# A change to a kernel

A Trainium2 kernel in raw Bass for eight cores. Each change is traced through the code before it is run; then its result is given, and at the end why.

## The inputs

From the reference program:

~~~python
kernel_name = 'mk_recurrent_d1_jaxref_r8_af2b8f'
~~~

The reference program's inputs, by name, type and shape, before any split over the cores:

~~~text
L0_attn_hidden_states: float32 [2, 512, 256]
L0_attn_Wq: float32 [256, 2048]
L0_attn_Wk: float32 [256, 2048]
L0_attn_Wv: float32 [256, 2048]
L0_attn_conv_q_w: float32 [2048, 4]
L0_attn_conv_k_w: float32 [2048, 4]
L0_attn_conv_v_w: float32 [2048, 4]
L0_attn_A_log: float32 [1, 1, 16, 1]
L0_attn_Wfa: float32 [256, 128]
L0_attn_Wfb: float32 [128, 2048]
L0_attn_dt_bias: float32 [2048]
L0_attn_Wb: float32 [256, 16]
L0_attn_Wga: float32 [256, 128]
L0_attn_Wgb: float32 [128, 2048]
L0_attn_o_norm_w: float32 [128]
L0_attn_Wo: float32 [2048, 256]
L0_ffn_gate_w: float32 [64, 256]
L0_ffn_gu_w: float32 [64, 128, 256]
L0_ffn_dp_w: float32 [64, 256, 64]
L0_ffn_sh_gate_w: float32 [64, 256]
L0_ffn_sh_up_w: float32 [64, 256]
L0_ffn_sh_down_w: float32 [256, 64]
L0_ffn_sh_gate1_w: float32 [1, 256]
~~~

## The kernel

This version passes the check below. Parts that the changes do not touch are left out, as marked.

~~~python
from contextlib import ExitStack
import numpy as np
import concourse.bass as bass
from concourse import mybir
F32 = mybir.dt.float32
U32 = mybir.dt.uint32
ACT = mybir.ActivationFunctionType
ALU = mybir.AluOpType
AX_X = mybir.AxisListType.X
CORES = 8
P = 128
BATCH, SEQ, HID = 2, 512, 256
HEADS, D = 16, 128
KT = HID // P
CH = 128
NC = SEQ // CH
HALF = CH // 2
LEV = 7
TILE = 32
TAIL = SEQ // (CORES // BATCH)
T0 = SEQ - TAIL
EXT = SEQ + TAIL
HEXT = EXT // 2
TAPS = 4
QW = TAIL + TAPS - 1
EXPERTS, INNER = 64, 64
PAIRS = EXPERTS // 2
PPU = PAIRS // HEADS
WPC = 8 * P + 3 * TAPS
NORM_EPS, LN_EPS = 1e-6, 1e-5
SMALL = 2.0 ** -7
NEG_BIG = -3.0e38
TOT_AT = [0] + [sum(EXT >> n for n in range(1, l)) for l in range(1, LEV + 1)]
NCONST = NC * P + P + 8 + 2 * HEADS + 1
assert TAIL == CH == P and PPU * HEADS == PAIRS
def build(nc, x_in, wproj, wout, wab, wrouter, wshared, wsh_down, wgu, wdown, consts_in, masks,
          beta_dram, route_dram, out):
    with ExitStack() as ctx:
        def sb(name, *shape, dt=F32):
            return ctx.enter_context(nc.sbuf_tensor(name, [shape[0], *shape[1:]], dt))
        def ps(name):
            return ctx.enter_context(nc.psum_tensor(name, [P, 512], F32))
        def sem(name):
            return ctx.enter_context(nc.semaphore(name))
        consts = sb("const_sb", P, NCONST)
        ident4 = consts[:, 0:NC * P]
        ident = consts[:, 0:P]
        ones = consts[:, NC * P:(NC + 1) * P]
        BI = (NC + 1) * P
# ... lines 50 to 68 left out
        def ring(name, n, cols, dt=F32):
            t = sb(name, P, n, cols, dt=dt)
            return lambda u: t[:, u % n, :]
        relz, ez, lz, hz = [ring(n, 2, SEQ) for n in ("relz", "ez", "lz", "hz")]
        small = ring("small", 2, SEQ)
        E = ring("E", 2, EXT)
# ... lines 75 to 79 left out
        tot = ring("tot", 3, EXT)
        Bt_all = sb("Bt", P, 2, LEV - 2, SEQ)
        Pt_all = sb("Pt", P, 3, TAIL)
        def Bt(u, l):
            return Bt_all[:, u % 2, l - 2, :]
        def Pt(u):
            return Pt_all[:, u % 3, :]
        Tt = ring("Tt", 3, SEQ)
        T = ring("T", 2, SEQ)
        W = ring("W", 2, SEQ)
# ... lines 90 to 93 left out
        R, U, S = [ring(n, 4, P) for n in ("R", "U", "S")]
        osq, ogw, orn, osc = [sb(n, P, TAIL) for n in ("osq", "ogw", "orn", "osc")]
        sg = ring("sg", 2, PPU * TAIL)
        FB = [ps("FB0"), ps("FB1"), ps("FB2")]
        LV = [ps("LV0"), ps("LV1")]
        IA, CHB, ACC = ps("IA"), ps("CHB"), ps("ACC")
        bank_w, bank_t = IA[:, 0:SEQ // 2], IA[:, SEQ // 2:SEQ]
        ch_r, ch_u, ch_s, ch_o = [CHB[:, n * P:(n + 1) * P] for n in range(4)]
        acc_f, acc_s = ACC[:, 0:HID], ACC[:, HID:2 * HID]
        steps = """project_g abs_z relu_z exp_z log_z square_z small_z poly_z select_z decay_z exp_g copy_e
# ... lines 104 to 107 left out
            inv_first diag_p turn_k copy_k
            out out_square out_gate out_norm out_log out_rsqrt out_scale out_project""".split()
        steps += [f"{n}{l}" for n in ("keys", "queries") for l in range(1, LEV + 1)]
        steps += [f"{n}{l}" for n in ("inv_w", "copy_w", "inv_t") for l in range(2, LEV)]
# ... lines 112 to 115 left out
        def series(name, parts):
            counted = sem(name)
            for n, part in enumerate(parts):
                done[f"{name}{part}"] = counted
                place[f"{name}{part}"] = (len(parts), n)
# ... lines 121 to 132 left out
        def after(eng, step, u):
            u = min(u, HEADS - 1)
            if u >= 0:
                per, n = place[step]
                eng.wait_ge(done[step], u * per + n + 1)
        d_x, d_const, d_mask, d_wab, d_pw = [sem(n) for n in ("d_x", "d_const", "d_mask", "d_wab", "d_pw")]
        d_beta, d_route, d_wbc, d_out = [sem(n) for n in ("d_beta", "d_route", "d_wbc", "d_out")]
        d_wp, d_bb, d_gu, d_dw, d_wo = [[sem(f"{n}{i}") for i in range(2)] for n in ("d_wp", "d_bb", "d_gu", "d_dw", "d_wo")]
        pro_v, pro_a, pro_p, pro_g = [sem(n) for n in ("pro_v", "pro_a", "pro_p", "pro_g")]
        end_v, end_a = sem("end_v"), sem("end_a")
        def loaded(eng, slots, u):
            eng.wait_ge(slots[u % 2], 16 * (u // 2 + 1))
        def run(step, u, *part):
            if 0 <= u < HEADS:
                step(u, *part)
        def halves(ap, s):
            return ap.rearrange("p (n two s) -> p n two s", two=2, s=s)
        def first(ap, s):
            return halves(ap, s)[:, :, 0, :]
        def second(ap, s):
            return halves(ap, s)[:, :, 1, :]
        def split(ap, s):
            return ap.rearrange("p (n s) -> p n s", s=s)
        def blocks(s):
            return [(2 * n * s, n * s) for n in range(HALF // s)]
        def chunk(ap, c):
            return ap[:, c * CH:(c + 1) * CH]
        def weight(u, n):
            return wpc[:, u % 2, n * P:(n + 1) * P]
        def tap_of(u, n, j):
            at = 8 * P + n * TAPS + j
            return wpc[:, u % 2, at:at + 1]
        def totals(u, l):
            if l == 0:
                return E(u)
            return tot(u)[:, TOT_AT[l]:TOT_AT[l] + (EXT >> l)]
# ... lines 169 to 179 left out
        sh_silu = xn[0:INNER, 1, 128:256]
        sh_hidden = pro[0:INNER, 0:TAIL]
        beta_sb = xn[0:HEADS, 2:4, :].rearrange("p a b -> p (a b)")
        stat = pro[:, 1192:1280]
        neg_mean, var, rstd = [stat[:, NC * n:NC * (n + 1)] for n in range(3)]
        top8, rsum, shg = stat[:, 16:24], stat[:, 24:25], stat[:, 25:26]
        sqx = Bt_all[:, 0, 0:2, :].rearrange("p a b -> p (a b)").rearrange("p (c h) -> p c h", c=NC)
        block = ctx.enter_context(nc.Block())
        @block.sync
        def _(sp):
            sp.dma_start(xw[:, :, :], x_in.rearrange("(t p) h -> p t h", p=P)).then_inc(d_x, 16)
            sp.dma_start(consts[:, :], consts_in).then_inc(d_const, 16)
            sp.dma_start(wab_sb, wab).then_inc(d_wab, 16)
            def load_projections(u):
                for step in ("project_g", "project_k", "project_v", "project_q", "conv_k3", "conv_v3", "conv_q3"):
                    after(sp, step, u - 2)
                sp.dma_start(wpc[:, u % 2, :], wproj[u * P:(u + 1) * P, :]).then_inc(d_wp[u % 2], 16)
            def load_beta(u):
                after(sp, "beta_k", u - 2)
                sp.dma_start(bb[:, u % 2, :], beta_dram[u:u + 1, :].to_broadcast([P, SEQ])).then_inc(d_bb[u % 2], 16)
            def load_gate_up(u):
                after(sp, "expert_up", u - 2)
                after(sp, "expert_gate", u - 2)
                sp.dma_start(gu[:, u % 2, :, :, :, :].rearrange("p a k g c -> p (a k g c)"),
                             wgu[u * P:(u + 1) * P, :]).then_inc(d_gu[u % 2], 16)
            def load_down(u):
                after(sp, "expert_down", u - 2)
                sp.dma_start(dw[:, u % 2, :, :].rearrange("p a h -> p (a h)"),
                             wdown[u * P:(u + 1) * P, :]).then_inc(d_dw[u % 2], 16)
            def load_out(u):
                after(sp, "out_project", u - 2)
                sp.dma_start(wo[:, u % 2, :], wout[u * P:(u + 1) * P, :]).then_inc(d_wo[u % 2], 16)
            load_projections(0)
            sp.dma_start(wsh_sb, wshared).then_inc(d_pw, 16)
            sp.dma_start(wr_sb, wrouter).then_inc(d_pw, 16)
            sp.dma_start(wsd_sb, wsh_down).then_inc(d_pw, 16)
            load_gate_up(0)
            sp.dma_start(mask[:, :, :], masks).then_inc(d_mask, 16)
            load_projections(1)
            load_down(0)
            sp.wait_ge(pro_a, PA_ROUTE)
            sp.dma_start(route_dram, route_t).then_inc(d_route, 16)
            sp.wait_ge(pro_a, PA_BETA)
            sp.dma_start(beta_dram, beta_sb).then_inc(d_beta, 16)
            sp.wait_ge(d_beta, 16)
            load_beta(0)
            sp.wait_ge(d_route, 16)
            for e in range(2):
                sp.dma_start(wbc[e * INNER:(e + 1) * INNER, :, :],
                             route_dram.rearrange("(n e) t -> e n t", e=2)[e:e + 1].to_broadcast([INNER, PAIRS, TAIL]))\
                    .then_inc(d_wbc, 16)
            load_beta(1)
            load_gate_up(1)
            load_down(1)
            load_out(0)
            load_out(1)
            for i in range(2, HEADS + 3):
                if 2 <= i < HEADS:
                    load_projections(i)
                if 2 <= i - 2 < HEADS:
                    load_down(i - 2)
                if 2 <= i - 1 < HEADS:
                    load_beta(i - 1)
                if 2 <= i < HEADS:
                    load_gate_up(i)
                if 2 <= i - 3 < HEADS:
                    load_out(i - 3)
            sp.wait_ge(end_v, END_OUT)
            sp.dma_start(out, xn[:, 3, :]).then_inc(d_out, 16)
            sp.wait_ge(d_out, 16)
        @block.tensor
        def _(pe):
            mm = pe.matmul
            def project_g(u):
                loaded(pe, d_wp, u)
                after(pe, "log_k", u - 1)
                mm(FB[0][:, :], weight(u, 6), fa[:, :], start=True, stop=True).then_inc(done["project_g"], 1)
            def project_k(u, k):
                if k == 0:
                    loaded(pe, d_wp, u)
                    after(pe, "log_q", u - 1)
                m = mm(FB[1][:, :], weight(u, 2 + k), xT[:, k, :], start=k == 0, stop=k == KT - 1)
                if k == KT - 1:
                    m.then_inc(done["project_k"], 1)
            def project_v(u, k):
                if k == 0:
                    loaded(pe, d_wp, u)
                    after(pe, "conv_q3", u - 1)
                m = mm(FB[2][:, :], weight(u, 4 + k), xT[:, k, :], start=k == 0, stop=k == KT - 1)
                if k == KT - 1:
                    m.then_inc(done["project_v"], 1)
            def project_q(u):
                loaded(pe, d_wp, u)
                after(pe, "copy_v", u - 1)
                after(pe, "conv_v3", u)
                for k in range(KT):
                    mm(FB[2][:, 0:QW], weight(u, k), xT[:, k, SEQ - QW:SEQ], start=k == 0, stop=k == KT - 1)
                mm(FB[2][:, 2 * P:2 * P + TAIL], weight(u, 7), ga[:, :], start=True, stop=True)\
                    .then_inc(done["project_q"], 1)
            def norm_k(u):
                after(pe, "square_k", u)
                after(pe, "expert_hidden", u)
                mm(FB[0][:, :], ones, sq_k(u), start=True, stop=True).then_inc(done["norm_k"], 1)
            def norm_q(u):
                after(pe, "square_q", u)
                after(pe, "conv_k3", u)
                mm(FB[1][:, 0:TAIL], ones, sq_q(u), start=True, stop=True).then_inc(done["norm_q"], 1)
            def level(u, l):
                s = 1 << l
                bank = LV[(0, 1, 0, 0, 0, 0, 1)[l]]
                if l == 0:
                    after(pe, "pair", u)
                elif l == 1:
                    after(pe, "fold", u)
                    after(pe, "fold_copy", u)
                else:
                    after(pe, f"keys{l}", u)
                    after(pe, f"queries{l}", u)
                if l == 0:
                    after(pe, "keep5", u - 1)
                elif l == 1:
                    after(pe, "keep6", u - 1)
                elif l == 2:
                    after(pe, "keep0", u)
                    after(pe, "inv_first", u)
                    after(pe, "diag_p", u)
                    after(pe, "fold_mul1", u)
                elif l == 3:
                    after(pe, "keep2", u)
                elif l == 4:
                    after(pe, "keep3", u)
                elif l == 5:
                    after(pe, "keep4", u)
                elif l == 6:
                    after(pe, "keep1", u)
                    after(pe, "inv1", u)
                if l == 0:
                    mm(bank[:, 0:HEXT + TAIL], ones, pairs(u), start=True, stop=True).then_inc(done["level0"], 1)
                    return
                if l == 1:
                    for c in range(NC):
                        mm(bank[:, c * HALF:(c + 1) * HALF], chunk(Kf(u), c), Qf(u)[:, c * HALF:(c + 1) * HALF],
                           start=True, stop=True)
                    mm(split(bank[:, SEQ // 2:HEXT], s), Ks(u)[:, T0:SEQ], second(KpQ(u)[:, SEQ:EXT], s),
                       start=True, stop=True).then_inc(done["level1"], 1)
                    return
                for c in range(NC):
                    n = 1 if c < NC - 1 else 2
                    to = split(bank[:, c * HALF:(c + n) * HALF], s)
                    q = second(KpQ(u)[:, c * CH:(c + n) * CH], s)
                    if s < TILE:
                        m = mm(to, chunk(Ks(u), c), q, start=True, stop=True)
                        continue
                    for b, (at, _) in enumerate(blocks(s)):
                        m = mm(to[at:at + s, b::HALF // s, :], chunk(Ks(u), c)[:, at:at + s], q[:, b::HALF // s, :],
                               start=True, stop=True)
                m.then_inc(done[f"level{l}"], 1)
            def turn_half(u):
                after(pe, f"inv{LEV - 2}", u)
                after(pe, "copy_k", u)
                half = slice(0, HALF)
                for c in range(NC):
                    m = pe.transpose(chunk(FB[0], c)[half, half], chunk(Tt(u), c)[half, half], ident[half, half])
                m.then_inc(done["turn_half"], 1)
            def inv_w(u, l):
                s = 1 << l
                after(pe, f"keep{l}", u)
                after(pe, f"turn_t{l - 1}" if l < LEV - 1 else "copy_half", u)
                if l == 2:
                    after(pe, "inv6", u - 1)
                elif l == 3:
                    after(pe, "inv2", u)
                elif l == 4:
                    after(pe, "inv3", u)
                elif l == 5:
                    after(pe, "inv4", u)
                elif l == 6:
                    after(pe, "inv5", u)
                for c in range(NC):
                    if s < TILE:
                        m = mm(split(bank_w[:, c * HALF:(c + 1) * HALF], s), chunk(Bt(u, l), c),
                               first(chunk(T(u), c), s), start=True, stop=True)
                        continue
                    for at, to in blocks(s):
                        fst, snd = slice(at, at + s), slice(at + s, at + 2 * s)
                        m = mm(bank_w[snd, c * HALF + to:c * HALF + to + s], chunk(Bt(u, l), c)[fst, snd],
                               chunk(T(u), c)[fst, fst], start=True, stop=True)
                m.then_inc(done[f"inv_w{l}"], 1)
            def inv_t(u, l):
                s = 1 << l
                after(pe, f"copy_w{l}", u)
                if l == 2:
                    after(pe, "copy_w2", u)
                elif l == 3:
                    after(pe, "copy_w3", u)
                elif l == 4:
                    after(pe, "copy_w4", u)
                elif l == 5:
                    after(pe, "copy_w5", u)
                elif l == 6:
                    after(pe, "copy_w6", u)
                for c in range(NC):
                    if s < TILE:
                        m = mm(split(bank_t[:, c * HALF:(c + 1) * HALF], s), chunk(W(u), c),
                               second(chunk(Tt(u), c), s), start=True, stop=True)
                        continue
                    for at, to in blocks(s):
                        fst, snd = slice(at, at + s), slice(at + s, at + 2 * s)
                        m = mm(bank_t[fst, c * HALF + to:c * HALF + to + s], chunk(W(u), c)[snd, fst],
                               chunk(Tt(u), c)[snd, snd], start=True, stop=True)
                m.then_inc(done[f"inv_t{l}"], 1)
            def turn_v(u):
                after(pe, "silu_v", u)
                after(pe, "conv_v3", u + 1)
                after(pe, "conv_q3", u)
                for c in range(NC):
                    m = pe.transpose(chunk(FB[2], c), chunk(act_v(u), c), ident)
                m.then_inc(done["turn_v"], 1)
            def turn_k(u):
                after(pe, f"keys{LEV}", u)
                after(pe, "abs_z", u + 2)
                after(pe, "relu_z", u + 2)
                after(pe, "log_k", u + 1)
                after(pe, "copy_half", u - 1)
                for c in range(NC - 1):
                    m = pe.transpose(chunk(FB[0], c), chunk(Ks(u), c), ident)
                m.then_inc(done["turn_k"], 1)
            def old(u, c):
                after(pe, f"state{c - 1}", u)
                after(pe, f"queries{LEV}", u)
                if c == 1:
                    after(pe, "state0", u)
                elif c == 2:
                    after(pe, "state1", u)
                elif c == 3:
                    after(pe, "state2", u)
                mm(ch_r, chunk(KpQ(u), c), S(2 * u + c % 2), start=True, stop=True).then_inc(done[f"old{c}"], 1)
            def solve(u, c):
                if c == 0:
                    after(pe, f"inv{LEV - 1}", u)
                    after(pe, "copy_v", u)
                else:
                    after(pe, f"right{c}", u)
                if c == 0:
                    after(pe, "out_log", u - 1)
                elif c == 1:
                    after(pe, "right1", u)
                elif c == 2:
                    after(pe, "right2", u)
                elif c == 3:
                    after(pe, "right3", u)
                mm(ch_u, chunk(Tt(u), c), R(2 * u + c % 2) if c else chunk(vT(u), 0), start=True, stop=True)\
                    .then_inc(done[f"solve{c}"], 1)
            def grow(u, c):
                after(pe, f"copy_u{c}", u)
                after(pe, "copy_k", u)
                if c == 0:
                    after(pe, "copy_u0", u)
                elif c == 1:
                    after(pe, "copy_u1", u)
                elif c == 2:
                    after(pe, "copy_u2", u)
                mm(ch_s, chunk(ksT(u), c), U(2 * u + c % 2), start=True, stop=True).then_inc(done[f"grow{c}"], 1)
            def read_out(u):
                c = NC - 1
                after(pe, f"copy_u{c}", u)
                after(pe, "diag_p", u)
                after(pe, f"keep{LEV - 1}", u)
                after(pe, "copy_u3", u)
                mm(ch_o, S(2 * u + c % 2), KpQ(u)[:, SEQ:EXT], start=True, stop=False)
                mm(ch_o, U(2 * u + c % 2), Pt(u), start=False, stop=True).then_inc(done["out"], 1)
            def out_norm(u):
                after(pe, "out_square", u)
                after(pe, "out_gate", u)
                mm(ch_r, ones, osq[:, :], start=True, stop=True).then_inc(done["out_norm"], 1)
            def out_project(u):
                after(pe, "out_scale", u)
                loaded(pe, d_wo, u)
                mm(acc_s, osc[:, :], wo[:, u % 2, :], start=False, stop=u == HEADS - 1).then_inc(done["out_project"], 1)
            def expert_gate_up(u, g):
                if g == 0:
                    loaded(pe, d_gu, u)
                    after(pe, "copy_half", u - 2)
                    after(pe, "abs_z", u)
                    after(pe, "relu_z", u)
                for a in range(PPU):
                    for k in range(KT):
                        m = mm(FB[0][:, (g * PPU + a) * TAIL:(g * PPU + a + 1) * TAIL], gu[:, u % 2, a, k, g, :],
                               xT[:, k, T0:SEQ], start=k == 0, stop=k == KT - 1)
                m.then_inc(done[("expert_gate", "expert_up")[g]], 1)
            def expert_down(u):
                loaded(pe, d_dw, u)
                after(pe, "expert_weigh", u)
                for a in range(PPU):
                    m = mm(acc_f, sg(u)[:, a * TAIL:(a + 1) * TAIL], dw[:, u % 2, a, :], start=False,
                           stop=False)
                m.then_inc(done["expert_down"], 1)
            pe.wait_ge(d_const, 16)
            for h in range(2):
                pe.wait_ge(pro_v, PV_XN + 2 * h)
                for k in range(KT):
                    for t in range(2):
                        m = pe.transpose(LV[h][:, (2 * k + t) * P:(2 * k + t + 1) * P],
                                         xn[:, 2 * h + t, k * P:(k + 1) * P], ident)
                m.then_inc(pro_p, 1)
            pe.wait_ge(d_wab, 16)
            pe.wait_ge(pro_a, PA_XT)
            pe.wait_ge(pro_v, PV_XT)
            for k in range(KT):
                m = mm(FB[0][:, :], wab_sb[:, k, 0:P], xT[:, k, :], start=k == 0, stop=k == KT - 1)
            m.then_inc(pro_p, 1)
            for k in range(KT):
                m = mm(FB[1][:, 0:TAIL], wab_sb[:, k, P:2 * P], xT[:, k, T0:SEQ], start=k == 0, stop=k == KT - 1)
            m.then_inc(pro_p, 1)
            pe.wait_ge(d_pw, 48)
            for k in range(KT):
                m = mm(CHB[:, 0:EXPERTS + 1], xT[:, k, T0:SEQ], wr_sb[:, k, :], start=k == 0, stop=k == KT - 1)
            m.then_inc(pro_p, 1)
            for g in range(2):
                for k in range(KT):
                    m = mm(LV[0][0:INNER, g * TAIL:(g + 1) * TAIL], wsh_sb[:, k, g * INNER:(g + 1) * INNER],
                           xT[:, k, T0:SEQ], start=k == 0, stop=k == KT - 1)
            m.then_inc(pro_p, 1)
            def finish_prologue():
                for k in range(KT):
                    m = mm(IA[0:HEADS, :], wsh_sb[:, k, P:P + HEADS], xT[:, k, :], start=k == 0, stop=k == KT - 1)
                m.then_inc(pro_p, 1)
                pe.wait_ge(pro_g, 1)
                mm(ACC[:, :], W(0)[:, 0:P], ident4, start=True, stop=False)
                pe.wait_ge(pro_v, PV_SH)
                pe.transpose(CHB[0:EXPERTS, P:P + TAIL], routed, ident)
                mm(CHB[:, 2 * P:2 * P + HID], sh_hidden, wsd_sb, start=True, stop=True).then_inc(pro_p, 1)
            pe.wait_ge(pro_a, PA_GA)
            for i in range(HEADS + 4):
                if i == 1:
                    finish_prologue()
                if i == 2:
                    pe.wait_ge(pro_a, PA_ROUTE)
                    pe.wait_ge(pro_v, PV_END)
                run(expert_gate_up, i - 1, 0)
                run(inv_w, i - 3, 6)
                run(level, i - 2, 2)
                run(inv_t, i - 3, 6)
                run(expert_gate_up, i - 1, 1)
                run(out_project, i - 4)
                run(inv_w, i - 2, 2)
                run(solve, i - 3, 0)
                run(level, i - 2, 3)
                run(grow, i - 3, 0)
                run(inv_t, i - 2, 2)
                run(project_v, i, 0)
                run(expert_down, i - 2)
                run(old, i - 3, 1)
                run(level, i - 2, 4)
                run(solve, i - 3, 1)
                run(inv_w, i - 2, 3)
                run(project_v, i, 1)
                run(grow, i - 3, 1)
                run(inv_t, i - 2, 3)
                run(norm_q, i - 1)
                run(old, i - 3, 2)
                run(norm_k, i - 1)
                run(level, i - 2, 5)
                run(solve, i - 3, 2)
                run(inv_w, i - 2, 4)
                run(project_g, i)
                run(grow, i - 3, 2)
                run(inv_t, i - 2, 4)
                run(level, i - 2, 6)
                run(project_k, i, 0)
                run(old, i - 3, 3)
                run(project_k, i, 1)
                run(inv_w, i - 2, 5)
                run(solve, i - 3, 3)
                run(level, i - 1, 0)
                run(turn_k, i - 2)
                run(inv_t, i - 2, 5)
                run(read_out, i - 3)
                run(turn_v, i - 1)
                run(level, i - 1, 1)
                run(turn_half, i - 2)
                run(project_q, i)
                run(out_norm, i - 3)
        @block.vector
        def _(ve):
            stt, ts, tt = ve.scalar_tensor_tensor, ve.tensor_scalar, ve.tensor_tensor
            def poly_z(u):
                after(ve, "square_z", u)
                stt(hz(u), hz(u), 13.0 / 16, ez(u), ALU.add, ALU.mult).then_inc(done["poly_z"], 1)
            def copy_e(u):
                after(ve, "exp_g", u)
                after(ve, "queries1", u - 2)
                ve.tensor_copy(E(u)[:, SEQ:EXT], E(u)[:, T0:SEQ]).then_inc(done["copy_e"], 1)
            def select_z(u):
                after(ve, "poly_z", u)
                after(ve, "small_z", u)
                after(ve, "log_z", u)
                ve.copy_predicated(lz(u), small(u).bitcast(U32), hz(u)).then_inc(done["select_z"], 1)
            def decay_z(u):
                after(ve, "select_z", u)
                after(ve, "relu_z", u)
                stt(lz(u), lz(u), neg_exp_a[:, u:u + 1], relz(u), ALU.mult, ALU.subtract)\
                    .then_inc(done["decay_z"], 1)
            def conv_k(u, j):
                if j == 1:
                    after(ve, "tap_k", u)
                else:
                    after(ve, f"conv_k{j - 1}", u)
                stt(act_k(u)[:, j:SEQ], FB[1][:, 0:SEQ - j], tap_of(u, 1, TAPS - 1 - j), act_k(u)[:, j:SEQ],
                    ALU.mult, ALU.add).then_inc(done[f"conv_k{j}"], 1)
            def conv_v(u, j):
                if j == 1:
                    after(ve, "tap_v", u)
                else:
                    after(ve, f"conv_v{j - 1}", u)
                stt(act_v(u)[:, j:SEQ], FB[2][:, 0:SEQ - j], tap_of(u, 2, TAPS - 1 - j), act_v(u)[:, j:SEQ],
                    ALU.mult, ALU.add).then_inc(done[f"conv_v{j}"], 1)
            def conv_q(u, j):
                if j == 1:
                    after(ve, "tap_q", u)
                    after(ve, "gate_copy", u)
                else:
                    after(ve, f"conv_q{j - 1}", u)
                stt(act_q(u), FB[2][:, TAPS - 1 - j:QW - j], tap_of(u, 0, TAPS - 1 - j), act_q(u),
                    ALU.mult, ALU.add).then_inc(done[f"conv_q{j}"], 1)
            def unit_k(u):
                after(ve, "rsqrt_k", u)
                after(ve, "silu_k", u)
                after(ve, "beta_k", u - 2)
                tt(kn(u), act_k(u), rn_k(u), ALU.mult).then_inc(done["unit_k"], 1)
            def unit_q(u):
                after(ve, "rsqrt_q", u)
                after(ve, "silu_q", u)
                after(ve, "level0", u - 2)
                tt(qn(u), act_q(u), rn_q(u), ALU.mult).then_inc(done["unit_q"], 1)
            def decay_k(u):
                after(ve, "unit_k", u)
                after(ve, "exp_g", u)
                after(ve, f"old{NC - 1}", u - 3)
                after(ve, f"level{LEV - 1}", u - 3)
                stt(KpQ(u)[:, 0:SEQ], kn(u), -1.0, E(u)[:, 0:SEQ], ALU.mult, ALU.mult).then_inc(done["decay_k"], 1)
            def decay_q(u):
                after(ve, "unit_q", u)
                after(ve, "exp_g", u)
                after(ve, "out", u - 3)
                tt(KpQ(u)[:, SEQ:EXT], qn(u), E(u)[:, T0:SEQ], ALU.mult).then_inc(done["decay_q"], 1)
            def queries(u, l):
                s = 1 << (l - 1)
                after(ve, f"level{l - 1}" if l > 1 else "pair", u)
                if l == 1:
                    after(ve, "copy_e", u)
                else:
                    after(ve, f"total{l - 1}", u)
                lo = CH if l == LEV else 0
                q = second(KpQ(u)[:, lo:EXT], s)
                by = halves(totals(u, l - 1)[:, lo // s:], 1)[:, :, 0, :]
                tt(q, q, by.to_broadcast([P, (EXT - lo) // (2 * s), s]), ALU.mult).then_inc(done[f"queries{l}"], 1)
            def keep(u, l):
                s = 1 << l
                bank = LV[(0, 1, 0, 0, 0, 0, 1)[l]]
                after(ve, f"level{l}", u)
                if l > 1:
                    after(ve, f"inv_w{l}", u - 2)
                    ve.copy_predicated(second(Bt(u, l), s), split(mask[:, l, 0:SEQ // 2].bitcast(U32), s),
                                       split(bank[:, 0:SEQ // 2], s))
                    after(ve, f"keep{l - 1}", u)
                elif l == 1:
                    after(ve, "diag_p", u)
                else:
                    after(ve, "out", u - 3)
                ve.copy_predicated(second(Pt(u), s), split(mask[:, l, SEQ // 2:HEXT].bitcast(U32), s),
                                   split(bank[:, SEQ // 2:HEXT], s)).then_inc(done[f"keep{l}"], 1)
            def diag_p(u):
                after(ve, "keep0", u)
                ve.copy_predicated(Pt(u), ident.bitcast(U32), LV[(0, 1, 0, 0, 0, 0, 1)[0]][:, HEXT:HEXT + TAIL])\
                    .then_inc(done["diag_p"], 1)
            def inverse(u, l):
                s = 1 << l
                if l == 0:
                    after(ve, "level0", u)
                    after(ve, f"solve{NC - 1}", u - 3)
                    src = LV[(0, 1, 0, 0, 0, 0, 1)[0]][:, 0:SEQ // 2]
                elif l == 1:
                    after(ve, "level1", u)
                    src = LV[(0, 1, 0, 0, 0, 0, 1)[1]][:, 0:SEQ // 2]
                else:
                    after(ve, f"inv_t{l}", u)
                    src = bank_t
                ve.copy_predicated(second(Tt(u), s), split(mask[:, l, 0:SEQ // 2].bitcast(U32), s), split(src, s))\
                    .then_inc(done[f"inv{l}" if l else "inv_first"], 1)
            def fold(u):
                after(ve, "level0", u)
                after(ve, "keys1", u)
                after(ve, "queries1", u)
                after(ve, "level1", u - 2)
                below = split(LV[(0, 1, 0, 0, 0, 0, 1)[0]][:, 0:SEQ // 2], 2)
                k, q = split(Ks(u), 4), split(KpQ(u)[:, 0:SEQ], 4)
                kf, qf = split(Kf(u), 4), split(Qf(u), 2)
                tt(kf[:, :, 0], k[:, :, 1], below[:, :, 0], ALU.mult).then_inc(done["fold_mul0"], 1)
                tt(qf[:, :, 1], q[:, :, 2], below[:, :, 1], ALU.mult).then_inc(done["fold_mul1"], 1)
                after(ve, "fold_mul1", u)
                tt(kf[:, :, 0], kf[:, :, 0], k[:, :, 0], ALU.add)
                tt(qf[:, :, 1], qf[:, :, 1], q[:, :, 3], ALU.add).then_inc(done["fold"], 1)
            def turn_t(u, l):
                after(ve, f"inv{l}", u)
                if l == 1:
                    after(ve, "inv_first", u)
                    after(ve, f"inv_w{LEV - 1}", u - 2)
                else:
                    after(ve, f"inv_w{l}", u)
                if 2 << l < TILE:
                    t = ve.transpose(T(u), Tt(u))
                else:
                    t = ve.transpose(first(T(u), TILE), first(Tt(u), TILE))
                t.then_inc(done[f"turn_t{l}"], 1)
            def right(u, c):
                after(ve, f"old{c}", u)
                after(ve, "copy_v", u)
                after(ve, f"solve{c}", u - 2)
                tt(R(2 * u + c % 2), chunk(vT(u), c), ch_r, ALU.add).then_inc(done[f"right{c}"], 1)
            def state(u, c):
                after(ve, f"grow{c}", u)
                after(ve, "out", u - 2)
                if c == 0:
                    ve.tensor_copy(S(2 * u + 1), ch_s).then_inc(done["state0"], 1)
                    return
                after(ve, f"state{c - 1}", u)
                after(ve, f"total{LEV}", u)
                stt(S(2 * u + (c + 1) % 2), S(2 * u + c % 2), totals(u, LEV)[:, c:c + 1], ch_s, ALU.mult, ALU.add)\
                    .then_inc(done[f"state{c}"], 1)
            def expert_hidden(u):
                after(ve, "expert_silu", u)
                after(ve, "expert_up", u)
                tt(sg(u), sg(u), FB[0][:, PPU * TAIL:2 * PPU * TAIL], ALU.mult).then_inc(done["expert_hidden"], 1)
            def out_gate(u):
                after(ve, "out_square", u)
                after(ve, "gate_sigmoid", u)
                after(ve, "out_scale", u - 1)
                stt(ogw[:, :], ch_o, onorm, gate(u), ALU.mult, ALU.mult).then_inc(done["out_gate"], 1)
            def out_scale(u):
                after(ve, "out_rsqrt", u)
                after(ve, "out_gate", u)
                after(ve, "out_project", u - 1)
                tt(osc[:, :], ogw[:, :], orn[:, :], ALU.mult).then_inc(done["out_scale"], 1)
            def chained(ins, n):
                ins.then_inc(pro_v, 1)
                ve.wait_ge(pro_v, n)
# ... lines 727 to 729 left out
            for h in range(2):
                c = slice(2 * h, 2 * h + 2)
                ve.wait_ge(pro_a, PA_SQ + 2 * h)
                ve.tensor_reduce(var[:, c], sqx[:, c, :], AX_X, ALU.add).then_inc(pro_v, 1)
            ve.wait_ge(pro_a, PA_RSTD)
            for c in range(NC):
                ts(xn[:, c, :], xw[:, c, :], neg_mean[:, c:c + 1], rstd[:, c:c + 1], ALU.add, ALU.mult).then_inc(pro_v, 1)
            ve.wait_ge(pro_p, 1)
            ve.tensor_copy(xT[:, :, 0:2 * P], LV[0][:, :].rearrange("p (k t) -> p k t", k=KT)).then_inc(pro_v, 1)
            ve.wait_ge(pro_a, PA_EXPA)
            ts(neg_exp_a[:, :], exp_a[:, :], -1.0, None, ALU.mult)
            tt(exp_a_dt[:, :], exp_a[:, :], dt_bias, ALU.mult).then_inc(pro_v, 1)
# ... lines 742 to 746 left out
            chained(tt(logits, logits, top8[:, 0:1].to_broadcast([P, EXPERTS]), ALU.subtract), PV_CENTRED)
            ve.wait_ge(pro_a, PA_EXPR)
            chained(tt(routed, lmask, logits, ALU.mult), PV_CENTRED + 1)
            chained(ve.tensor_reduce(rsum, routed, AX_X, ALU.add), PV_CENTRED + 2)
            chained(ve.reciprocal(rsum, rsum), PV_CENTRED + 3)
            chained(ts(routed, routed, rsum, None, ALU.mult), PV_ROUTE)
            for i in range(HEADS + 4):
                if i == 1:
                    ve.wait_ge(pro_a, PA_SH)
                    tt(sh_hidden, sh_silu, LV[0][0:INNER, TAIL:2 * TAIL], ALU.mult).then_inc(pro_v, 1)
                    ve.wait_ge(pro_g, PG_END)
                    ve.wait_ge(d_mask, 16)
                if i == 2:
                    ve.wait_ge(pro_p, 8)
                    ve.wait_ge(pro_a, PA_SHG)
                    ts(f_shared[:, :], CHB[:, 2 * P:2 * P + HID], shg, None, ALU.mult).then_inc(pro_v, 1)
                run(keep, i - 2, 1)
# ... lines 764 to 825 left out
        def _(ac):
            A = ac.activation
            LOGEXP = "natural_log_exp_and_others"
            def abs_z(u):
                after(ac, "project_g", u)
                after(ac, "select_z", u - 2)
                A(ez(u), FB[0][:, :], ACT.Abs, bias=dt_bias[:, u:u + 1]).then_inc(done["abs_z"], 1)
            def relu_z(u):
                after(ac, "project_g", u)
                after(ac, "decay_z", u - 2)
                A(relz(u), FB[0][:, :], ACT.Relu, bias=exp_a_dt[:, u:u + 1], scale=exp_a[:, u:u + 1])\
                    .then_inc(done["relu_z"], 1)
            def exp_z(u):
                after(ac, "abs_z", u)
                A(ez(u), ez(u), ACT.Exp, scale=-1.0).then_inc(done["exp_z"], 1)
            def log_z(u):
                after(ac, "exp_z", u)
                after(ac, "exp_g", u - 2)
                A(lz(u), ez(u), ACT.Ln, bias=one).then_inc(done["log_z"], 1)
            def square_z(u):
                after(ac, "exp_z", u)
                after(ac, "select_z", u - 2)
                A(hz(u), ez(u), ACT.Square, bias=poly_bias, scale=3.0 ** -0.5).then_inc(done["square_z"], 1)
            def small_z(u):
                after(ac, "exp_z", u)
                after(ac, "select_z", u - 2)
                A(small(u), ez(u), ACT.Relu, scale=-1.0, bias=small_bound).then_inc(done["small_z"], 1)
            def exp_g(u):
                after(ac, "decay_z", u)
                after(ac, "queries1", u - 2)
                after(ac, "keys1", u - 2)
                after(ac, "total1", u - 2)
                A(E(u)[:, 0:SEQ], lz(u), ACT.Exp).then_inc(done["exp_g"], 1)
            def tap_k(u):
                after(ac, "project_k", u)
                after(ac, "unit_k", u - 2)
                A(act_k(u), FB[1][:, :], ACT.Copy, scale=tap_of(u, 1, TAPS - 1)).then_inc(done["tap_k"], 1)
            def tap_v(u):
                after(ac, "project_v", u)
                after(ac, "turn_v", u - 2)
                A(act_v(u), FB[2][:, :], ACT.Copy, scale=tap_of(u, 2, TAPS - 1)).then_inc(done["tap_v"], 1)
            def tap_q(u):
                after(ac, "project_q", u)
                after(ac, "unit_q", u - 2)
                A(act_q(u), FB[2][:, TAPS - 1:QW], ACT.Copy, scale=tap_of(u, 0, TAPS - 1)).then_inc(done["tap_q"], 1)
            def gate_copy(u):
                after(ac, "project_q", u)
                after(ac, "out_gate", u - 3)
                A(gate(u), FB[2][:, 2 * P:2 * P + TAIL], ACT.Copy).then_inc(done["gate_copy"], 1)
            def silus(u):
                if u == 0:
                    ac.wait_ge(pro_p, 6)
                    A(sh_silu, LV[0][0:INNER, 0:TAIL], ACT.Silu).then_inc(pro_a, 1)
                after(ac, "expert_gate", u)
                after(ac, "expert_up", u)
# ... lines 881 to 889 left out
                if u == 0:
                    ac.wait_ge(pro_p, 8)
                    A(route_t, CHB[0:EXPERTS, P:P + TAIL], ACT.Copy).then_inc(pro_a, 1)
                    A(beta_sb, IA[0:HEADS, :], ACT.Sigmoid).then_inc(pro_a, 1)
                    A(shg, shared_gate, ACT.Sigmoid).then_inc(pro_a, 1)
                A(gate(u), gate(u), ACT.Sigmoid).then_inc(done["gate_sigmoid"], 1)
                ac.preload_act_table_set(LOGEXP)
            def log_k(u):
                after(ac, "norm_k", u)
                after(ac, "unit_k", u - 2)
                A(rn_k(u), FB[0][:, :], ACT.Ln, bias=eps).then_inc(done["log_k"], 1)
            def rsqrt_k(u):
                after(ac, "log_k", u)
                A(rn_k(u), rn_k(u), ACT.Exp, scale=-0.5).then_inc(done["rsqrt_k"], 1)
            def log_q(u):
                after(ac, "norm_q", u)
                after(ac, "unit_q", u - 2)
                A(rn_q(u), FB[1][:, 0:TAIL], ACT.Ln, bias=eps).then_inc(done["log_q"], 1)
            def rsqrt_q(u):
                after(ac, "log_q", u)
                A(rn_q(u), rn_q(u), ACT.Exp, scale=-0.5, bias=lscale).then_inc(done["rsqrt_q"], 1)
            def copy_half(u):
                after(ac, "turn_half", u)
                after(ac, f"inv_w{LEV - 2}", u)
                A(first(T(u)[0:HALF], HALF), first(FB[0][0:HALF, :], HALF), ACT.Copy).then_inc(done["copy_half"], 1)
            def copy_w(u, l):
                s = 1 << l
                after(ac, f"inv_w{l}", u)
                if l == 2:
                    after(ac, f"inv_t{LEV - 1}", u - 2)
                else:
                    after(ac, f"inv_t{l - 1}", u)
                A(first(W(u), s), split(bank_w, s), ACT.Copy).then_inc(done[f"copy_w{l}"], 1)
            def copy_v(u):
                after(ac, "turn_v", u)
                after(ac, f"right{NC - 1}", u - 3)
                after(ac, "solve0", u - 3)
                A(vT(u), FB[2][:, :], ACT.Copy).then_inc(done["copy_v"], 1)
            def copy_k(u):
                after(ac, "turn_k", u)
                after(ac, f"grow{NC - 2}", u - 2)
                A(ksT(u), FB[0][:, 0:SEQ - TAIL], ACT.Copy).then_inc(done["copy_k"], 1)
            def copy_u(u, c):
                after(ac, f"solve{c}", u)
                after(ac, "out", u - 2)
                A(U(2 * u + c % 2), ch_u, ACT.Copy).then_inc(done[f"copy_u{c}"], 1)
            def out_square(u):
                after(ac, "out", u)
                after(ac, "out_norm", u - 1)
                A(osq[:, :], ch_o, ACT.Square).then_inc(done["out_square"], 1)
            def out_log(u):
                after(ac, "out_norm", u)
                after(ac, "out_scale", u - 1)
                A(orn[:, :], ch_r, ACT.Ln, scale=1.0 / D, bias=eps).then_inc(done["out_log"], 1)
            def out_rsqrt(u):
                after(ac, "out_log", u)
                A(orn[:, :], orn[:, :], ACT.Exp, scale=-0.5).then_inc(done["out_rsqrt"], 1)
            ac.preload_act_table_set(LOGEXP)
            ac.wait_ge(d_const, 16)
            A(exp_a[:, :], a_log, ACT.Exp).then_inc(pro_a, 1)
            ac.wait_ge(pro_v, PV_MEAN)
            for c in range(NC):
                A(sqx[:, c, :], xw[:, c, :], ACT.Square, bias=neg_mean[:, c:c + 1]).then_inc(pro_a, 1)
            ac.wait_ge(pro_v, PV_VAR)
            A(var, var, ACT.Ln, bias=ln_eps, scale=1.0 / HID).then_inc(pro_a, 1)
            ac.wait_ge(pro_a, PA_RSTD - 1)
            A(rstd, var, ACT.Exp, scale=-0.5).then_inc(pro_a, 1)
            ac.wait_ge(pro_p, 2)
            A(xT[:, :, 2 * P:4 * P], LV[1][:, :].rearrange("p (k t) -> p k t", k=KT), ACT.Copy).then_inc(pro_a, 1)
            ac.wait_ge(pro_p, 3)
            A(fa[:, :], FB[0][:, :], ACT.Copy).then_inc(pro_a, 1)
            ac.wait_ge(pro_p, 4)
            A(ga[:, :], FB[1][:, 0:TAIL], ACT.Copy).then_inc(pro_a, 1)
            ac.wait_ge(pro_v, PV_CENTRED)
            A(logits, logits, ACT.Exp).then_inc(pro_a, 1)
            for i in range(HEADS + 4):
                run(copy_w, i - 3, 6)
# ... lines 967 to 999 left out
        def _(gp):
            tt = gp.tensor_tensor
            def square_k(u):
                after(gp, "silu_k", u)
                after(gp, "norm_k", u - 2)
                tt(sq_k(u), act_k(u), act_k(u), ALU.mult).then_inc(done["square_k"], 1)
            def square_q(u):
                after(gp, "silu_q", u)
                after(gp, "norm_q", u - 2)
                tt(sq_q(u), act_q(u), act_q(u), ALU.mult).then_inc(done["square_q"], 1)
            def beta_k(u):
                loaded(gp, d_bb, u)
                after(gp, "unit_k", u)
                after(gp, "turn_k", u - 2)
                after(gp, f"level{LEV - 1}", u - 2)
                tt(Ks(u), kn(u), bb[:, u % 2, :], ALU.mult).then_inc(done["beta_k"], 1)
            def total(u, l):
                src = totals(u, l - 1)
                if l == 1:
                    after(gp, "copy_e", u)
                    after(gp, f"state{NC - 2}", u - 3)
                else:
                    after(gp, f"total{l - 1}", u)
                by = src.rearrange("p (n two) -> p n two", two=2)
                tt(totals(u, l), by[:, :, 0], by[:, :, 1], ALU.mult).then_inc(done[f"total{l}"], 1)
            def keys(u, l):
                s = 1 << (l - 1)
                after(gp, f"level{l - 1}" if l > 1 else "pair", u)
                if l == 1:
                    after(gp, "exp_g", u)
                else:
                    after(gp, f"total{l - 1}", u)
                hi = SEQ - CH if l == LEV else SEQ
                k = first(Ks(u)[:, 0:hi], s)
                by = halves(totals(u, l - 1)[:, 0:hi // s], 1)[:, :, 1, :]
                tt(k, k, by.to_broadcast([P, hi // (2 * s), s]), ALU.mult).then_inc(done[f"keys{l}"], 1)
            def pair(u):
                after(gp, "beta_k", u)
                after(gp, "decay_k", u)
                after(gp, "decay_q", u)
                after(gp, "unit_q", u)
                after(gp, "level0", u - 2)
                q, k = second(KpQ(u), 1), first(Ks(u), 1)
                tail = Ks(u)[:, T0:SEQ]
                tt(split(pairs(u)[:, 0:SEQ // 2], 1), q[:, 0:SEQ // 2, :], k, ALU.mult)
                tt(split(pairs(u)[:, SEQ // 2:HEXT], 1), q[:, SEQ // 2:HEXT, :], first(tail, 1), ALU.mult)
                tt(pairs(u)[:, HEXT:HEXT + TAIL], qn(u), tail, ALU.mult).then_inc(done["pair"], 1)
            def fold_copy(u):
                after(gp, "keys1", u)
                after(gp, "queries1", u)
                after(gp, "level1", u - 2)
                gp.tensor_copy(split(Kf(u), 4)[:, :, 1], split(Ks(u), 4)[:, :, 1])
                gp.tensor_copy(split(Qf(u), 2)[:, :, 0], split(KpQ(u)[:, 0:SEQ], 4)[:, :, 2]).then_inc(done["fold_copy"], 1)
            def expert_weigh(u):
                if u == 0:
                    gp.wait_ge(d_wbc, 32)
                after(gp, "expert_hidden", u)
                tt(sg(u), sg(u), wbc[:, PPU * u:PPU * (u + 1), :].rearrange("p a t -> p (a t)"), ALU.mult)\
                    .then_inc(done["expert_weigh"], 1)
# ... lines 1059 to 1064 left out
            for n in range(3):
                gp.tensor_copy(Tt(n), ident4).then_inc(pro_g, 1)
            gp.wait_ge(pro_v, PV_VAR)
            for n in range(2):
# ... lines 1069 to 1090 left out
PA_EXPA, PA_SQ, PA_RSTD, PA_XT, PA_FA, PA_GA, PA_EXPR, PA_SH, PA_ROUTE, PA_BETA, PA_SHG = 1, 3, 7, 8, 9, 10, 11, 12, 13, 14, 15
PV_MEAN, PV_VAR, PV_XN, PV_XT, PV_LOGITS, PV_CENTRED, PV_ROUTE, PV_SH, PV_END = 2, 4, 6, 9, 11, 15, 19, 20, 21
PG_END = 8
END_OUT = 3
def kernel(**inputs):
# ... lines 1096 to 1098 left out
    def k_tiles(w):
        return w.reshape(KT, P, -1).transpose(1, 0, 2)
    def per_head(w):
        return w.reshape(KT, P, HEADS, D).transpose(2, 1, 0, 3)
    def head_cols(w, n):
        return w.reshape(HEADS, D, n)
# ... lines 1105 to 1111 left out
    consts[:, 0:NC * P] = np.tile(np.eye(P, dtype=np.float32), (1, NC))
    consts[:, NC * P:(NC + 1) * P] = 1.0
    at = (NC + 1) * P
    consts[:, at:at + 6] = [NORM_EPS, -0.5 * np.log(D), LN_EPS, 1.0, -0.25 * 3.0 ** 0.5, SMALL]
    consts[:, at + 8:at + 8 + HEADS] = g["dt_bias"].reshape(HEADS, D).T
    consts[:, at + 8 + HEADS:at + 8 + 2 * HEADS] = np.broadcast_to(g["A_log"].reshape(1, HEADS), (P, HEADS))
    consts[:, at + 8 + 2 * HEADS] = g["o_norm_w"]
    masks = np.zeros((P, LEV, NC + 1, HALF), np.float32)
    for l in range(LEV):
        s = 1 << l
        i = np.arange(CH).reshape(-1, 2, s)[:, 1].reshape(-1)
        j = np.arange(CH)[:, None]
        masks[:, l] = ((j // (2 * s) == i // (2 * s)) & (j % (2 * s) < s)).astype(np.float32)[:, None, :]
    shared = {
# ... lines 1126 to 1145 left out
    aps = [nc.dram_tensor(k, v.shape, F32, kind="ExternalInput").ap() for k, v in in_maps[0].items()]
    beta = nc.dram_tensor("beta_rows", [HEADS, SEQ], F32, kind="Internal").ap()
    route = nc.dram_tensor("route_rows", [EXPERTS, TAIL], F32, kind="Internal").ap()
    out = nc.dram_tensor("out", [TAIL, HID], F32, kind="ExternalOutput").ap()
# ... lines 1150 to 1154 left out
~~~

## The check

Each version is built for the chip and then run in the instruction-level simulator with its race detector on. The run must end, and the outputs must be finite and agree with the reference within bounds. A version can fail by a data race, a semaphore race, a deadlock, NaN or inf, wrong values, a read of memory that it has not written, or a refusal by the build. The simulator fills memory that was never written with NaN and refuses most reads of bytes that still belong to an earlier tile. The race detector takes semaphore waits and drains, with what follows from them, as order. Queue order serves between TensorE's matmuls and transposes, except in the row-tile case below; on another engine it does not order a compute instruction's write after an earlier compute instruction's read, whatever the distance. It also counts as data races, when nothing orders them, two engines on one PSUM bank and 32-partition quadrant, reads included; two matmuls from different row tiles of one tiling mode into one bank and quadrant; and two Pool instructions in which different Q7 cores both read or both write the same 16 partitions, the cores being counted from each operand's start partition. A wait on an engine's compute instruction covers its earlier compute instructions. Most reads of SBUF or PSUM bytes last written under another tensor's name are refused, padding included.

## Change 1, to the kernel above

~~~diff
--- before.py
+++ after.py
@@ -357,8 +357,11 @@
                     after(pe, "inv5", u)
                 for c in range(NC):
                     if s < TILE:
-                        m = mm(split(bank_w[:, c * HALF:(c + 1) * HALF], s), chunk(Bt(u, l), c),
-                               first(chunk(T(u), c), s), start=True, stop=True)
+                        for b in range(CH // TILE):
+                            own = slice(b * TILE, (b + 1) * TILE)
+                            at = c * HALF + b * TILE // 2
+                            m = mm(split(bank_w[own, at:at + TILE // 2], s), chunk(Bt(u, l), c)[own, own],
+                                   first(chunk(T(u), c)[own, own], s), start=True, stop=True)
                         continue
                     for at, to in blocks(s):
                         fst, snd = slice(at, at + s), slice(at + s, at + 2 * s)
@@ -380,8 +383,11 @@
                     after(pe, "copy_w6", u)
                 for c in range(NC):
                     if s < TILE:
-                        m = mm(split(bank_t[:, c * HALF:(c + 1) * HALF], s), chunk(W(u), c),
-                               second(chunk(Tt(u), c), s), start=True, stop=True)
+                        for b in range(CH // TILE):
+                            own = slice(b * TILE, (b + 1) * TILE)
+                            at = c * HALF + b * TILE // 2
+                            m = mm(split(bank_t[own, at:at + TILE // 2], s), chunk(W(u), c)[own, own],
+                                   second(chunk(Tt(u), c)[own, own], s), start=True, stop=True)
                         continue
                     for at, to in blocks(s):
                         fst, snd = slice(at, at + s), slice(at + s, at + 2 * s)
~~~

### Trace

1. The diff has two hunks, both in the PE block.
 - Hunk 1, `inv_w`, branch `s < TILE` (levels 2, 3, 4): one 128x128 by 64-column matmul per chunk becomes four. Each has `Bt[own, own]` stationary, `T[own, own]` moving, and output on partitions `own`, 16 columns of `bank_w` (IA columns 0 to 255).
 - Hunk 2, `inv_t`, same branch: `W[own, own]` and `Tt[own, own]`, output on `own`, 16 columns of `bank_t` (IA columns 256 to 511).
 - No semaphore, wait, buffer or count is altered.

2. Shapes, level 2 (s=4), c=0. For b=0, `own` = 0:32 and `at` = 0. The output `[32, 16]` splits to `[32, 4, 4]`. `first(chunk(T)[own, own], 4)` takes 32 columns as 4 groups of 2x4 and keeps 4x4, so the shapes match. For c=2, b=1, `own` = 32:64 and `at` = 128+16 = 144. For c=3, b=3, `own` = 96:128 and `at` = 192+48 = 240, ending at 256, the edge of `bank_w`. At s=16, 16 columns split to `[32, 1, 16]` and `first` gives `[32, 1, 16]`. Contraction is 32 rows and the output has 32 partitions, starting at 0/32/64/96, which are the legal row and column tile positions. Operands are SBUF in and PSUM out, fp32. Nothing here gives the build a reason to refuse.

3. Does dropping the other contraction rows lose terms? The mask is `(j // (2 * s) == i // (2 * s)) & (j % (2 * s) < s)`. For s up to 16, 2s is at most 32, so each kept entry of `Bt` lies inside one 32x32 diagonal block. `Tt` starts as identity and gains entries only under the same masks, and `T` is its transpose, so both are block diagonal at these levels. The needed products are all in `own` by `own`. The arithmetic on the diagonal blocks is unchanged.

4. Do the new row tiles collide in a bank and quadrant? Matmul b uses row tile 32b and writes quadrant b only. Across c, the same b is the same row tile. So no two different row tiles meet in one quadrant inside `inv_w` or inside `inv_t`.
 Between instructions: `inv_t(u, 2)` waits `copy_w2`, which waited `inv_w2`; `inv_w(u, 3)` waits `turn_t2` and `inv2`, which waited `inv_t2`. At level 5 row tile 0 writes quadrant 1 (`fst` rows, `snd` output), where level 4 used row tile 1; `inv_w5` waits `inv4`, which follows `inv_t4`. `inv_w(u, 2)` waits `inv6` of u-1. Each handover is ordered by a wait that runs through another engine, so the row-tile rule holds.

5. Does the single increment still cover the loop? `m` ends as the c=3, b=3 matmul and carries `.then_inc(done["inv_w2"], 1)`. The Trainium skill's TensorE page states that matmuls complete in program order even when they are packed as tiles, and the check says a wait covers earlier instructions. One increment per call remains, so `u * per + n + 1` is unaffected. No race or deadlock comes from it.

6. What is now left unwritten in `bank_w`? Per 64-column chunk, quadrant b receives columns 16b to 16b+15 only. In c=0, partitions 0:32 get columns 0:16, partitions 32:64 get 16:32, 64:96 get 32:48, and 96:128 get 48:64. Before the change, `bank_w[:, c*64:(c+1)*64]` was written on all 128 partitions. Now three quarters of the area is not written by level 2.

7. Who reads that area? `A(first(W(u), s), split(bank_w, s), ACT.Copy)` in `copy_w`. `split(bank_w, s)` keeps partitions 0:128 and all 256 columns: for s=4 it is `[128, 64, 4]`. So `copy_w(0, 2)` reads, for example, partition 32, column 0, and partition 0, column 16.

8. Could an earlier write cover those bytes under the name IA? The PE block names IA only through `bank_w`, `bank_t` and `mm(IA[0:HEADS, :], wsh_sb[...], ...)` in `finish_prologue`. HEADS is 16, so that last one writes partitions 0:16, columns 0:512. It runs at i=1. The first `inv_w` is `run(inv_w, i - 2, 2)` at i=2, u=0. Partition 0, column 16 is therefore covered (stale, finite logits), but partition 16, column 16 and partition 32, column 0 are not.
 The level 5 and 6 writes come later than `copy_w2(0)`, and they touch only `snd` partitions. GpSimd and DMA cannot reach PSUM by the Trainium skill's PSUM page. The omitted Vector and Scalar lines cannot be read, but no printed line there seeds IA. On the printed lines nothing wrote partition 32, column 0.

9. Does the order help? `copy_w(0, 2)` waits `inv_w2` to reach 1, then copies all 128 partitions. The wait covers the matmuls but not bytes they never address. The read happens on every schedule.

10. Second reader, `bank_t`. `inverse(0, 2)` does `copy_predicated(second(Tt(u), s), mask, split(src, s))` with `src = bank_t` over 128 partitions. Level 2 wrote quadrant b only in its 16 columns per chunk, so partition 32, column 256 is also unwritten. The mask is zero there, so no value is taken into `Tt`, yet the source operand spans those bytes. This comes after `copy_w2(0)`.

11. Would the copied NaN reach a result? `W` off the diagonal would hold NaN. The `inv_t` levels 2 to 4 now read `W[own, own]` only. At level 5, `W[snd, fst]` comes from `copy_w5`, whose `bank_w[snd, ...]` was written in full by `inv_w5`. Level 6 is alike. So the NaN need not reach the output, and wrong output values are not the expected sign. The illegal read itself remains.

12. Weighing. Shapes, tile positions, algebra, increments and row-tile order all close. What does not close is the full-width `copy_w2(0)` over an IA whose off-diagonal quadrants have no writer, certain on every schedule and ahead of the `inverse` read. The forecast is a stop at that Scalar copy for reading PSUM never written. NaN passing into `W` is the same event under another label, and is the rival letter.

Verdict before the run: it reads memory that it has not written, or goes out of bounds (chance of passing: 5 in 100).

### Result

The version read memory that it had not written, or went out of bounds.

~~~text
RuntimeError: Attempt to read data for psum tensor IA (id: 6) accessed memory that's partially uninitialized
~~~

## Trying a fix

Steps 6 to 8 found this: IA in the message is the bank whose `bank_w` half `copy_w(0, 2)` copies whole, and "partially uninitialized" is its off-diagonal blocks. One zero matmul over all of IA, before the beta logits, supplies them and also serves step 10's `bank_t` read.

~~~diff
--- before.py
+++ after.py
@@ -508,8 +508,9 @@
             m.then_inc(pro_p, 1)
             def finish_prologue():
+                pe.wait_ge(pro_g, 1)
+                mm(IA[:, :], W(0)[:, 0:P], ident4, start=True, stop=True)
                 for k in range(KT):
                     m = mm(IA[0:HEADS, :], wsh_sb[:, k, P:P + HEADS], xT[:, k, :], start=k == 0, stop=k == KT - 1)
                 m.then_inc(pro_p, 1)
-                pe.wait_ge(pro_g, 1)
                 mm(ACC[:, :], W(0)[:, 0:P], ident4, start=True, stop=False)
                 pe.wait_ge(pro_v, PV_SH)
~~~

The zero matmul writes all 128 partitions and 512 columns of IA, so both full-width readers find finite data; later `start=True` matmuls clear bits, not data. Stale values reach only unused `W` blocks or masked positions. No count changes. The moved wait likely announces the zeroed `W(0)`, as the ACC seed already needs. The remaining risk is a row-tile clash that the stop hid, though the printed waits order each handover. Chance of passing: 88 in 100.

The patched version passed the check.

The run confirms that one full write of IA satisfies both full-width readers, and that no row-tile clash lay behind the stop; the patched version was not run on a chip. It only quiets the check: the bytes it supplies are unused or masked. The try's "only unused `W` blocks" is too narrow: `copy_w` at levels 5 and 6 also copies such bytes into diagonal blocks of `W`, as told under step 11 below. The block matmuls all stay. The beta-logit matmuls now start behind `pro_g`. That this count announces a zeroed `W(0)` rests on left-out lines, as the try's "likely" allows.

## Why change 1 failed

The rule comes from the check: a PSUM read may not span bytes that no instruction wrote. In the passing kernel the full-width level 2 matmuls had written every byte that the two readers span.

No wrong value was at stake. Levels 5 and 6 of `inv_t` read only blocks that their own `inv_w` wrote. By the code, stale off-diagonal bytes would not reach a result on a chip (not run).

The trace in hindsight. The forecast was right. Steps 6 to 9 decided it: the written columns, the full-width reader, and the search for an earlier writer.

Step 8 is false in "they touch only `snd` partitions": `inv_t` at levels 5 and 6 writes `bank_t[fst, ...]`, also in IA.

Step 11 is loose in "`bank_w[snd, ...]` was written in full by `inv_w5`", which is true of the matching columns only: for c=0 it writes partitions 32:64 at columns 0:32 and 96:128 at columns 32:64. Those are the parts that `W[snd, fst]` needs. The step also misses that unwritten bytes enter diagonal blocks: `copy_w5` takes `bank_w[0:32, 16:32]` into `W[0:32, 16:32]`, and two heads later `inv_t` at levels 2 to 4 reads that slot as `W[own, own]`. Each level's `copy_w` first overwrites the columns that `first(W(u), s)` names, and the other columns feed only output partitions that the mask drops, so its conclusion holds.

Step 3 is unsupported in "both are block diagonal at these levels" from u = 3 on. The printed lines set the three `Tt` slots to identity only once, so a reused slot can still hold the level 5 and 6 entries of u - 3. `turn_t` also transposes each 32x32 block in place, so `T` is the transpose of `Tt` only inside the diagonal blocks. Its argument that the arithmetic is unchanged therefore reaches only the first three heads. The stop at head 0 does not turn on it, and the patched version's outputs agree with the reference within bounds.

Step 12 is too wide in "off-diagonal quadrants have no writer": as step 8 says, the beta logits wrote partitions 0:16. The other partitions had no printed writer, so the forecast stands.

Step 8 also leaned on left-out Vector and Scalar lines; the message confirms that IA had unwritten bytes. The second read, `bank_t` in step 10, is covered in the patched version, whose zero matmul spans columns 256:512 too.

To carry over. When a full-width PSUM matmul is cut into diagonal blocks, list the bytes no longer written, strike out those that another instruction writes before they are read, and compare the rest with the full extent of each later read, even where those values are masked or unused.
